# A change to a kernel

A Trainium2 kernel in raw Bass. Each change is traced through the code before it is run; then its result is given, and at the end why.

## The inputs

From the reference program:

~~~python
kernel_name = 'mk_macaron_d1_jaxref_r4_c7fbf4'
~~~

The reference program's inputs, by name, type and shape:

~~~text
L0_attn_hidden_states: float32 [8, 512, 256]
L0_attn_Wq: float32 [256, 256]
L0_attn_bq: float32 [256]
L0_attn_Wk: float32 [256, 256]
L0_attn_bk: float32 [256]
L0_attn_Wv: float32 [256, 256]
L0_attn_bv: float32 [256]
L0_ffn_gamma1: float32 [256]
L0_ffn_Wq: float32 [256, 256]
L0_ffn_bq: float32 [256]
L0_ffn_Wdown: float32 [256, 64]
L0_ffn_bdown: float32 [64]
L0_ffn_Wup: float32 [64, 512]
L0_ffn_bup: float32 [512]
L0_ffn_Wo: float32 [256, 256]
L0_ffn_bo: float32 [256]
L0_ffn_gamma2: float32 [256]
L0_ffn_Wg: float32 [256, 8]
L0_ffn_bg: float32 [8]
L0_ffn_We: float32 [8, 256, 256]
~~~

## The kernel

This version passes the check below. Parts that the changes do not touch are left out, as marked.

~~~python
from contextlib import ExitStack
import concourse.bass as bass
from concourse import mybir
F32 = mybir.dt.float32
F32R = mybir.dt.float32r
ALU = mybir.AluOpType
ACT = mybir.ActivationFunctionType
AX = mybir.AxisListType
P = 128
BANK = 512
LN_EPS = 1e-5
RMS_EPS = 1e-6
EXPAND = "VPAAVPAV"
THREE = ((0, 0), (1, 0), (0, 1))
RING = {"hT": ("hT_hi", "hT_lo"), "down": ("la_hi", "la_lo"), "q": ("q_turn",), "turn_probs": ("at",), "turn_out": ("out_turn",),
        "oT": ("oT_hi", "oT_lo"), "wo": ("x1",), "h2T": ("h2_hi", "h2_lo"), "gate": ("gate_copy",), "gateT": ("gate_sub",),
        "a_hT": ("a_hT_hi", "a_hT_lo"), "qk": ("part",), "v": ("v_out",)}
WIDE = {"kv": ("kv_turn",), "scores": ("top",), "attend": ("mult",)}
TAKEN = RING | WIDE
def attention_plan(B, NT, KC):
    plan = []
    put = lambda *piece: plan.append(piece)
    units = 2 * NT * B
# ... lines 24 to 49 left out
def all_steps(B, NT, KC):
    steps = {}
    units = 2 * NT * B
    def put(engine, ns, step, *after):
        steps[step] = (engine, ns, after)
# ... lines 55 to 57 left out
    for n, (landed, hi, lo) in enumerate(((5000, 450, 450), (7100, 650, 720), (9200, 1300, 4500), (10500, 650, 720),
                                          (13000, 650, 1300), (13500, 250, 250), (28500, 1900, 4200), (30500, 1900, 4200),
                                          (33000, 650, 1300), (34000, 650, 1300), (35000, 650, 1300))):
# ... lines 61 to 66 left out
    for s in range(2 * B):
# ... lines 68 to 76 left out
            put("DVE", 720, ("hT_lo", s, k), ("hT_hi", s, k))
        put("PE", 1400, ("down", s), ("hT_lo", s, KC - 1), ("kv", s - 1, 1), ("split_lo", 0))
        put("ACT", 690, ("la_hi", s), ("down", s))
        put("DVE", 760, ("la_lo", s), ("la_hi", s))
        for p in range(NT // 2):
            c = 2 * s + p
            put("PE", 1650, ("q", s, p), ("hT_lo", s, KC - 1), ("scores", c - 3), ("split_lo", 1), ("rest_lo", 2))
            put("DVE", 1160, ("q_turn", s, p), ("q", s, p))
            put("PE", 1400, ("kv", s, p), ("la_lo", s), ("values", units - 2 * NT - 1) if s >= B else None, *((f"expand_{w}", c - 3) for w in "VPA"),
                ("split_lo", 3), ("rest_lo", 2))
            put("DVE", 2200, ("kv_turn", s, p), ("kv", s, p))
            for w, engine, ns in (("V", "DVE", 1900), ("P", "POOL", 1450), ("A", "ACT", 2150)):
# ... lines 89 to 101 left out
            put("PE", 440, ("oT", s, k), ("out_turn", 2 * s + 1), ("wo", s - 1, 1))
            put("ACT", 600, ("oT_hi", s, k), ("oT", s, k))
            put("DVE", 680, ("oT_lo", s, k), ("oT_hi", s, k))
        put("POOL", 2300, ("x1_base", s), ("scaled", s), ("half", s - 1), ("xs2", s - 1), ("score", units - 1) if s >= B else ("rest_lo", 10))
        for p in range(NT // 2):
            put("PE", 1650, ("wo", s, p), ("oT_lo", s, KC - 1), ("x1_base", s), ("rest_lo", 4))
            put("DVE", 680, ("x1", s, p), ("wo", s, p))
            put("ACT", 1200, ("square", s, p), ("x1", s, p), ("h2T", s - 1, KC - 1))
        put("DVE", 300, ("mean", s), ("square", s, 1))
# ... lines 111 to 135 left out
    def planned(engine, ns, step, *after):
        put(engine, ns, step, line.get(engine), *after)
        line[engine] = step
# ... lines 139 to 142 left out
    for piece in opening + plan:
        add = planned if piece in plan else put
# ... lines 145 to 161 left out
            add("ACT", 690, ("part", b, n), ("qk", b, n))
        elif name == "v":
            n = piece[2]
            add("PE", 2050, ("v", b, n), ("a_hT_lo", b, KC - 1), ("values", 8 * (b - 1) - 1))
            add("ACT", 600, ("v_out", b, n), ("v", b, n))
        elif name == "score":
            add("PE", 1100, ("score", u), ("part", u // 8, 3), ("a_exp", u - 1, 1), ("add", B - 1, NT - 1, 2), ("y", B - 1, NT - 1, 3),
                ("wo", B - 1, 1))
        elif name == "max":
# ... lines 171 to 179 left out
        elif name == "normalise":
            add("POOL", 3870, ("normalise", u), ("inverse", u), ("values", u - 2), ("ysum", B - 1, NT - 1))
        elif name == "values":
            add("PE", 1000, ("values", u), ("normalise", u), ("v_out", u // 8, 1), ("a_add", u // NT - 1))
            if u % NT == NT - 1:
                add("ACT", 570, ("ct", u // NT), ("values", u))
        elif name == "finish":
# ... lines 187 to 189 left out
def all_orders(steps, B, units, hop=150):
    follow, left, last = {p: [] for p in steps}, {}, {}
    for p, (engine, ns, after) in steps.items():
        earlier = [q for q in dict.fromkeys((*after, last.get(p[0]))) if q in steps]
# ... lines 194 to 211 left out
    orders = {n: [] for n in engines}
# ... lines 213 to 215 left out
    bank_of, before, end, came = {}, {}, {}, {}
# ... lines 217 to 220 left out
    def banks(p):
        if p in kept:
            return kept[p][:1]
        if p[0] in WIDE:
            return (3,)
        if p[0] in RING:
            return (7,) if p[0] in ("a_hT", "qk", "v") and p[1] else (5, 6, 7)
        return ()
    def empty(bank):
        p = holder[bank]
        return 0 if p is None else end.get(kept[p][1] if p in kept else (TAKEN[p[0]][-1], *p[1:]), never)
    def possible(p):
        start = max(ready[steps[p][0]][p], free[steps[p][0]])
        return max(start, min((empty(b) for b in banks(p)), default=-hop) + hop)
    while len(end) < len(steps):
        now, engine = min((min((possible(p) for p in ready[n]), default=never), n) for n in engines)
# ... lines 237 to 254 left out
    def __init__(self, sem):
        self.sem, self.n = sem, 0
    def step(self, ins):
        self.n += 1
        ins.then_inc(self.sem, 1)
def macaron(nc, a, out):
    x_dram = a["L0_attn_hidden_states"]
    B, S, D = x_dram.shape
    NT = S // P
    KC = D // P
    L = a["L0_ffn_Wdown"].shape[1]
    E = a["L0_ffn_We"].shape[0]
    H, HD = 16, D // 16
    G = 8
    GD = D // G
    T4 = P // HD // 2
    NR = 32
    HALF = P // 2
    WIN = 3 * H
    HQ = P // GD
    NHG = G // HQ
    assert S == BANK and KC == 2 and 2 * L == P and T4 == 4 and HD == 16 and HQ == 4
    ctx = ExitStack()
    with ctx:
        def sem(name):
            return ctx.enter_context(nc.semaphore(name))
        def sbt(scope, name, shape, dt=F32):
            return scope.enter_context(nc.sbuf_tensor(name, shape, dt))
        psum = ctx.enter_context(nc.psum_tensor("psum", [P, 8, BANK], F32))
        X = sbt(ctx, "X", [P, B, NT, D])
        ident = sbt(ctx, "ident", [P, P])
        mask8 = sbt(ctx, "mask8", [P, 2 * T4])
        mask4 = sbt(ctx, "mask4", [P, T4])
        half_neg = sbt(ctx, "half_neg", [P, 8])
        row1 = sbt(ctx, "row1", [2, 1])
        ones2 = sbt(ctx, "ones2", [P, P], F32R)
        wq = sbt(ctx, "wq", [P, 2, KC, D], F32R)
        wo = sbt(ctx, "wo", [P, 2, KC, D], F32R)
        wd = sbt(ctx, "wd", [P, 2, KC, 2 * L], F32R)
        wu = sbt(ctx, "wu", [P, 2, 2 * D], F32R)
        wg = sbt(ctx, "wg", [P, 2, KC, E], F32R)
        we = sbt(ctx, "we", [P, 2, KC, E, D], F32R)
        BQ, BU, BO, BV = (0, D), (D, 2 * D), (3 * D, D), (4 * D, D)
        NB = 5 * D
        bias = sbt(ctx, "bias", [P, NB], F32R)
        gam = sbt(ctx, "gam", [P, 2, KC])
        bdn = sbt(ctx, "bdn", [P, 1])
        bgate = sbt(ctx, "bgate", [E, 1])
        abq = sbt(ctx, "abq", [P, 2, KC])
        l_x = [sem(f"l_x{b}") for b in range(B)]
        l_wd, l_gam1, l_bdn, l_wq, l_bias, l_wu = (sem("l_" + n) for n in ("wd", "gam1", "bdn", "wq", "bias", "wu"))
        l_wo, l_wg, l_gam2, l_bgate, l_abq = (sem("l_" + n) for n in ("wo", "wg", "gam2", "bgate", "abq"))
        l_we = [sem(f"l_we{k}") for k in range(KC)]
        l_aw = [sem(f"l_aw{n}") for n in range(3)]
        s_out = sem("s_out")
        dve_own, act_own, pool_own = (Chain(sem(n)) for n in ("dve_own", "act_own", "pool_own"))
        s_const, s_pad, s_consts_dve, s_hi, s_lo, s_rest = (
            sem(n) for n in ("s_const", "s_pad", "s_consts_dve", "s_hi", "s_lo", "s_rest"))
        (s_stat, s_rstd, s_var2, s_rms1, s_rs, s_xs) = (sem(n) for n in ("s_stat", "s_rstd", "s_var2", "s_rms1", "s_rs", "s_xs"))
        (s_hT, s_hT_hi, s_hT_lo, s_down, s_la_hi, s_la_lo) = (
            sem(n) for n in ("s_hT", "s_hT_hi", "s_hT_lo", "s_down", "s_la_hi", "s_la_lo"))
        s_q, s_q_turned, s_kv, s_kv_turned = (sem(n) for n in ("s_q", "s_q_turned", "s_kv", "s_kv_turned"))
        s_kvx = {w: sem("s_kvx" + w) for w in "VPA"}
        (s_score, s_sub, s_exp, s_rc, s_pT, s_at, s_attend, s_on) = (
            sem(n) for n in ("s_score", "s_sub", "s_exp", "s_rc", "s_pT", "s_at", "s_attend", "s_on"))
        s_onT, s_ot = sem("s_onT"), sem("s_ot")
        (s_oT, s_oT_hi, s_oT_lo, s_x1p, s_wo, s_x1, s_sq, s_ms, s_rms2, s_xh, s_xs2) = (
            sem(n) for n in ("s_oT", "s_oT_hi", "s_oT_lo", "s_x1p", "s_wo", "s_x1", "s_sq", "s_ms", "s_rms2", "s_xh", "s_xs2"))
        (s_h2T, s_h2_hi, s_h2_lo, s_gl, s_gT, s_gTT, s_gsub, s_gexp, s_gate) = (
            sem(n) for n in ("s_h2T", "s_h2_hi", "s_h2_lo", "s_gl", "s_gT", "s_gTT", "s_gsub", "s_gexp", "s_gate"))
        s_em, s_ev, s_y, s_xi = (sem(n) for n in ("s_em", "s_ev", "s_y", "s_xi"))
        (a_stat, a_rstd, a_xs, a_hT, a_hT_hi, a_hT_lo, a_qk, a_part, a_vm, a_v) = (
            sem(n) for n in ("a_stat", "a_rstd", "a_xs", "a_hT", "a_hT_hi", "a_hT_lo", "a_qk", "a_part",
                             "a_vm", "a_v"))
        (a_score, a_max, a_shift, a_exp, a_total, a_inv, a_norm, a_values, a_ct, a_ctT, a_add) = (
            sem(n) for n in ("a_score", "a_max", "a_shift", "a_exp", "a_total", "a_inv", "a_norm",
                             "a_values", "a_ct", "a_ctT", "a_add"))
        def product(e, out_ap, terms, opened=False):
            for n, (l, r) in enumerate(terms):
                ins = e.matmul(out_ap, l, r, start=(n == 0 and not opened), stop=(n == len(terms) - 1), skip_group_check=opened)
            return ins
        def open_with_bias(e, bank, at, times):
            lo, n = at
            e.matmul(psum[:, bank, 0:times * n].rearrange("p (t n) -> p t n", t=times), ones2[:, :],
                     bias[:, lo:lo + n].unsqueeze(1).to_broadcast([P, times, n]), start=True, stop=False, skip_group_check=True)
        def three(hl, i, w):
            cols = slice(i * P, (i + 1) * P)
            return [(hl[:, x, k, cols], w[:, y, k]) for k in range(KC) for x, y in THREE]
        NQ = S // 2
        HH = G // 2
        EXR = 3
        AW_ORDER = (1, 0, 2)
        units = 2 * NT * B
        orders, bank_of, held, _ = all_orders(all_steps(B, NT, KC), B, units)
        def sb(name, shape, dt=F32):
            return sbt(ctx, name, shape, dt)
# ... lines 351 to 353 left out
        xs = sb("xs", [P, NT, D])
        hT = sb("hT", [P, 2, KC, S], F32R)
        la = sb("la", [P, S], F32R)
        qc = [sb(f"qc{n}", [P, NR // 2, WIN]) for n in range(3)]
        kvcs = sb("kvcs", [P, 3, NR, 2, HD])
        kvc = [kvcs[:, n] for n in range(3)]
        kvx = [sb(f"kvx{n}", [P, NR, 2, T4, HD]) for n in range(2)]
        late = sb("late", [P, 11 * BANK])
        x1, xs2, y = (late[:, n * NT * D:(n + 1) * NT * D].rearrange("p (i d) -> p i d", i=NT) for n in range(3))
# ... lines 363 to 368 left out
        at = [sb(f"at{n}", [P, NR // 2, WIN]) for n in range(2)]
        oT = sb("oT", [P, 2, KC, S], F32R)
        ssq = [sb(f"ssq{n}", [P, NT]) for n in range(2)]
        rms = [sb(f"rms{n}", [P, NT]) for n in range(2)]
        h2 = [sb(f"h2{n}", [P, 2, KC, S], F32R) for n in range(2)]
# ... lines 374 to 378 left out
        we_raw = [X[:, 4 + 2 * k:6 + 2 * k].rearrange("p b i d -> p (b i d)").rearrange("p (e n) -> p e n", e=E) for k in range(KC)]
        stage = kvx[0][:, :, :, :, :].rearrange("p r w t d -> p (r w t d)")
        ends = [0]
        for n in (KC * 2 * L, KC * D, KC * D, 2 * D, NB):
            ends.append(ends[-1] + n)
        raw_d = stage[:, ends[0]:ends[1]].rearrange("p (k r l) -> p k r l", k=KC, r=2)
        raw_q = stage[:, ends[1]:ends[2]].rearrange("p (k n) -> p k n", k=KC)
        raw_o = stage[:, ends[2]:ends[3]].rearrange("p (k n) -> p k n", k=KC)
        raw_u = stage[:, ends[3]:ends[4]]
        raw_g = sb("raw_g", [P, KC, E])[:, :, :]
        raw_b = stage[0:2, ends[4]:ends[5]]
        spare = h2[1][0:2, :, :, :].rearrange("p x k t -> p (x k t)").bitcast(F32)
        bhi, ones2f = spare[:, 0:NB], spare[:, NB:NB + P]
        def flat(t):
            return t[:, :, :, :, :].rearrange("p a b c d -> p (a b c d)")
        def scores_at(t, lo):
            return flat(t)[:, lo:lo + NQ * G]
        aw = [sb(f"aw{n}", [P, 2, KC, D], F32R) for n in range(3)]
# ... lines 397 to 410 left out
        tiles_of = ([0, 1], [2, 3])
# ... lines 412 to 450 left out
        before = {p: freed_by(q) for p, q in held.items() if q}
        def windows(e, left, right, w):
            for a4 in range(4):
                for half in range(2):
                    for j in range(4):
                        pi = 4 * a4 + j
                        for u in range(2):
                            rows = slice(u * HALF, (u + 1) * HALF)
                            ins = e.matmul(psum[32 * j:32 * j + 32, 3 + u, a4 * HALF:(a4 + 1) * HALF],
                                           left[rows, pi, half * H:half * H + 2 * H], right[rows, 2 * pi + half, w, :, :],
                                           start=(half == 0), stop=(half == 1), skip_group_check=True)
            return ins
        def of(u):
            return u // (2 * NT), u // NT % 2, u % NT
        def it_of(u):
            return u % (2 * NT)
        def half_bank(u, half):
            return 2 if half else 4 * (u % 2)
        def all_heads(u):
            lo = 0 if u % 2 == 0 else 2
            return psum[:, lo:lo + 4, :].rearrange("p k (g n) -> p n (k g)", g=2)
        def heads(u, half):
            b0 = half_bank(u, half)
            return psum[:, b0:b0 + 2, :].rearrange("p k (g n) -> p n (k g)", g=2)
        def pe_program(e):
            for piece in orders["PE"]:
# ... lines 477 to 495 left out
                elif name == "q":
                    p = piece[2]
                    if k == 0 and p == 0:
                        e.wait_ge(s_consts_dve, 3)
                        e.wait_ge(s_lo, 2)
                        e.wait_ge(s_rest, 1)
                    e.wait_ge(s_hT_lo, 2 * k + 2)
                    open_with_bias(e, b, BQ, 2)
                    for i in (2 * p, 2 * p + 1):
                        ins = product(e, psum[:, b, (i % 2) * D:(i % 2 + 1) * D], three(hT, i, wq), True)
                    ins.then_inc(s_q, 1)
                elif name == "kv":
                    p = piece[2]
                    if k == 0 and p == 0:
                        e.wait_ge(s_lo, 3)
                        e.wait_ge(s_rest, 1)
                    e.wait_ge(s_la_lo, k + 1)
                    for i in (2 * p, 2 * p + 1):
                        terms = [(la[:, i * P:(i + 1) * P], wu[:, y_, :]) for y_ in (0, 1)]
                        open_with_bias(e, 3 + i % 2, BU, 1)
                        ins = product(e, psum[:, 3 + i % 2, :], terms, True)
                    ins.then_inc(s_kv, 1)
                elif name == "scores":
                    c = piece[1]
# ... lines 520 to 548 left out
                elif name == "wo":
                    p = piece[2]
                    if k == 0 and p == 0:
                        e.wait_ge(s_rest, 2)
                    e.wait_ge(s_oT_lo, 2 * k + 2)
                    open_with_bias(e, b, BO, 2)
                    for i in (2 * p, 2 * p + 1):
                        ins = product(e, psum[:, b, (i % 2) * D:(i % 2 + 1) * D], three(oT, i, wo), True)
                    ins.then_inc(s_wo, 1)
                elif name == "h2T":
                    kk = piece[2]
# ... lines 560 to 593 left out
                elif name == "qk":
# ... lines 595 to 599 left out
                    terms = [(aw[w][:, y_, k, hg * P:(hg + 1) * P], hT[:, x_, k, :]) for k in range(KC) for x_, y_ in THREE]
                    product(e, psum[:, bk, :], terms).then_inc(a_qk, 1)
                elif name == "v":
                    b, n = piece[1:]
                    if b == 0 and n == 0:
                        e.wait_ge(s_rest, 8)
                    open_with_bias(e, bk, BV, 2)
                    for c, i in enumerate(tiles_of[n]):
                        ins = product(e, psum[:, bk, c * D:(c + 1) * D], three(hT, i, aw[2]), True)
                    ins.then_inc(a_vm, 1)
                elif name == "score":
                    u = piece[1]
# ... lines 612 to 638 left out
                elif name == "values":
                    u = piece[1]
                    b, nq, m = of(u)
                    e.wait_ge(a_v, 2 * b + 2)
                    e.wait_ge(a_norm, u + 1)
                    if m == 0 and u:
                        e.wait_ge(a_add, u // NT)
                    for hg in range(NHG):
                        for j in range(HQ):
# ... lines 648 to 659 left out
        def by_half(t):
            return t[:, :].rearrange("p (a u t g) -> p a u t g", a=4, u=2, g=H)
        def by_group(u):
            return psum[:, 3 + u, 0:BANK // 2].rearrange("p (a t g) -> p a t g", a=4, g=H)
        def expand(e, c, who, emit):
            if c == 0:
                e.wait_ge(s_consts_dve, 1)
                e.wait_ge(s_lo, 3)
                e.wait_ge(s_rest, 2)
            elif c > 1:
                e.wait_ge(s_attend, c - 1)
            if c == 2 * B:
                e.wait_ge(a_norm, units)
            elif c == 2 * B + 1:
                e.wait_ge(a_values, units - 1)
            e.wait_ge(s_q_turned, c + 1)
            e.wait_ge(s_kv_turned, c + 1)
            for n, owner in enumerate(EXPAND):
                if owner == who:
                    rows, t4 = slice(n // T4 * NR // 2, (n // T4 + 1) * NR // 2), n % T4
                    ins = emit(kvx[c % 2][:, rows, :, t4, :].rearrange("p r w d -> p (r w) d"),
                               kvc[c % 3][:, rows, :, :].rearrange("p r w d -> p (r w) d"), mask4[:, t4:t4 + 1])
            ins.then_inc(s_kvx[who], 1)
        def dve_program(e):
            own = dve_own
            def split_lo(dst_lo, src, dst_hi, load, count, hi):
                e.wait_ge(load, count)
                e.wait_ge(s_hi, hi)
                e.tensor_tensor(dst_lo, src, dst_hi.bitcast(F32), ALU.subtract).then_inc(s_lo, 1)
            e.wait_ge(s_const, 1)
            own.step(e.tensor_reduce(mask8[:, :], ident[:, :].rearrange("p (t c) -> p t c", c=HD), AX.X, ALU.add))
            e.wait_ge(own.sem, own.n)
            e.tensor_tensor(mask4[:, :], mask8[:, 0:T4], mask8[:, T4:], ALU.add).then_inc(s_consts_dve, 1)
            e.tensor_copy(row1[:, :], ident[0:2, 1:2]).then_inc(s_consts_dve, 1)
            e.wait_ge(s_const, 3)
            e.tensor_copy(ones2[0:2, :], ones2f).then_inc(s_consts_dve, 1)
            e.tensor_scalar(neg_id[:, :], ident[:, :], -1.0, None, ALU.mult).then_inc(s_consts_dve, 1)
            for piece in orders["DVE"]:
                name, k = piece[0], piece[1]
# ... lines 699 to 737 left out
                elif piece == ("split_lo", 1):
                    split_lo(wq[:, 1], raw_q, wq[:, 0], l_wq, 16, 2)
                elif piece == ("split_lo", 3):
                    split_lo(wu[:, 1], raw_u, wu[:, 0], l_wu, 32, 4)
                elif name == "hT_lo":
                    kk = piece[2]
                    e.wait_ge(s_hT_hi, 2 * k + kk + 1)
# ... lines 745 to 927 left out
        def act_program(e):
            own = act_own
            def split_hi(dst, src, load, count):
                e.wait_ge(load, count)
                e.activation(dst, src, ACT.Copy).then_inc(s_hi, 1)
            e.preload_act_table_set("natural_log_exp_and_others")
            for piece in orders["ACT"]:
# ... lines 935 to 939 left out
                elif piece == ("split_hi", 1):
                    split_hi(wq[:, 0], raw_q, l_wq, 16)
                elif piece == ("split_hi", 2):
                    split_hi(bhi.bitcast(F32R), raw_b, l_bias, 128)
                elif piece == ("split_hi", 3):
                    split_hi(wu[:, 0], raw_u, l_wu, 32)
                elif piece == ("split_hi", 4):
# ... lines 947 to 966 left out
                elif name == "la_hi":
                    if k == 0:
                        e.wait_ge(l_bdn, 32)
                    if k:
                        e.wait_ge(s_kv, 2 * k)
                    e.wait_ge(s_down, k + 1)
                    e.activation(la[:, :], psum[:, b, :], ACT.Identity, bias=bdn[:, 0:1]).then_inc(s_la_hi, 1)
                elif name == "expand_A":
                    expand(e, k, "A", lambda o, src, m_: e.activation(o, src, ACT.Copy, scale=m_))
                elif name == "exp":
                    c = piece[1]
# ... lines 978 to 1098 left out
        def pool_program(e):
            own = pool_own
            def rest_lo(dst_lo, src, dst_hi, load, hi):
                e.wait_ge(load, 16)
                e.wait_ge(s_hi, hi)
                e.tensor_tensor(dst_lo, src, dst_hi.bitcast(F32), ALU.subtract).then_inc(s_rest, 1)
            own.step(e.memset(ident[:, :], 0.0))
            e.wait_ge(own.sem, own.n)
            e.affine_select(out=ident[:, :], in_=ident[:, :], compare_op=ALU.not_equal, fill=1.0, base=0,
                            pattern=[[-1, P]], channel_multiplier=1).then_inc(s_const, 1)
            own.step(e.memset(half_neg[:, :], -0.5))
            e.memset(ones2f, 1.0).then_inc(s_const, 1)
            e.memset(ones2[:, :].bitcast(F32), 0.0).then_inc(s_const, 1)
            e.memset(bias[:, :].bitcast(F32), 0.0).then_inc(s_const, 1)
            for q in qc:
                e.memset(q[:, :, H:2 * H], 0.0).then_inc(s_pad, 1)
            for q in at:
                e.memset(q[:, :, H:2 * H], 0.0).then_inc(s_pad, 1)
            for piece in orders["POOL"]:
# ... lines 1118 to 1125 left out
                elif piece == ("rest_lo", 2):
                    e.wait_ge(s_hi, 3)
                    e.wait_ge(s_consts_dve, 2)
                    own.step(e.tensor_scalar(bhi.bitcast(F32R), bhi, row1[:, 0:1], 1.0, ALU.mult, ALU.mult))
                    e.wait_ge(own.sem, own.n)
                    e.wait_ge(s_const, 4)
                    e.tensor_tensor(bias[0:2, :], raw_b, bhi, ALU.subtract).then_inc(s_rest, 1)
                elif piece == ("rest_lo", 4):
                    rest_lo(wo[:, 1], raw_o, wo[:, 0], l_wo, 5)
# ... lines 1135 to 1155 left out
                    expand(e, k, "P", lambda o, src, m_: e.tensor_scalar(o, src, m_, 1.0, ALU.mult, ALU.mult))
                elif name == "x1_base":
# ... lines 1158 to 1165 left out
                    for i in range(NT):
                        ins = e.tensor_scalar(x1[:, i, :], X[:, s, i, :], r[:, 0, i:i + 1], nm[:, 1, i:i + 1],
                                              ALU.mult, ALU.add)
                    ins.then_inc(s_x1p, 1)
                elif name == "rms2":
                    e.wait_ge(s_ms, k + 1)
                    e.tensor_tensor(rms[k % 2][:, :], rms[k % 2][:, :], half_neg[:, 0:NT], ALU.pow).then_inc(s_rms2, 1)
# ... lines 1173 to 1182 left out
                elif name == "a_rstd":
# ... lines 1184 to 1190 left out
                    own.step(e.tensor_tensor(a_rs[:, 0, :], a_rs[:, 1, :], half_neg[:, 0:NT], ALU.pow))
                    e.wait_ge(own.sem, own.n)
                    e.tensor_tensor(a_rs[:, 2, :], a_rs[:, 2, :], a_rs[:, 0, :], ALU.mult).then_inc(a_rstd, 1)
                elif name == "normalise":
                    u = piece[1]
                    e.wait_ge(a_inv, u + 1)
                    if u >= 2:
# ... lines 1198 to 1201 left out
        def load_x(e, b):
            e.dma_start(X[:, b, :, :], x_dram[b].rearrange("(p i) d -> p i d", i=NT)).then_inc(l_x[b], 16)
        def sp_program(e):
# ... lines 1205 to 1211 left out
                e.dma_start(bdn[r * L:(r + 1) * L, :],
                            a["L0_ffn_bdown"].rearrange("(n o) -> n o", o=1)).then_inc(l_bdn, 16)
            e.dma_start(raw_q, a["L0_ffn_Wq"].rearrange("(k c) n -> c k n", c=P)).then_inc(l_wq, 16)
            for (lo, n), name in ((BQ, "L0_ffn_bq"), (BU, "L0_ffn_bup"), (BO, "L0_ffn_bo"), (BV, "L0_attn_bv")):
                for r in range(2):
                    e.dma_start(raw_b[r:r + 1, lo:lo + n], a[name].rearrange("(o n) -> o n", o=1)).then_inc(l_bias, 16)
            for r in range(2):
                e.dma_start(raw_u[r * L:(r + 1) * L, :], a["L0_ffn_Wup"]).then_inc(l_wu, 16)
            load_x(e, 1)
            e.dma_start(raw_o, a["L0_ffn_Wo"].rearrange("(k c) n -> c k n", c=P)).then_inc(l_wo, 16)
            e.dma_start(raw_g, a["L0_ffn_Wg"].rearrange("(k c) n -> c k n", c=P)).then_inc(l_wg, 16)
            e.dma_start(gam[:, 1, :], a["L0_ffn_gamma2"].rearrange("(k c) -> c k", c=P),
                        allow_slow_non_contiguous=True).then_inc(l_gam2, 16)
            e.dma_start(bgate[:, :], a["L0_ffn_bg"].rearrange("(n o) -> n o", o=1)).then_inc(l_bgate, 16)
            for n, name in enumerate(("L0_attn_bq", "L0_attn_bk")):
                e.dma_start(abq[:, n, :], a[name].rearrange("(k c) -> c k", c=P),
                            allow_slow_non_contiguous=True).then_inc(l_abq, 16)
            for b in range(2, 4):
                load_x(e, b)
# ... lines 1231 to 1243 left out
            def _(e):
                pe_program(e)
            @block.vector
            def _(e):
                dve_program(e)
            @block.scalar
            def _(e):
                act_program(e)
            @block.gpsimd
            def _(e):
                pool_program(e)
            @block.sync
            def _(e):
                sp_program(e)
_INS = ["L0_attn_hidden_states", "L0_attn_Wq", "L0_attn_bq", "L0_attn_Wk", "L0_attn_bk", "L0_attn_Wv", "L0_attn_bv",
        "L0_ffn_gamma1", "L0_ffn_Wq", "L0_ffn_bq", "L0_ffn_Wdown", "L0_ffn_bdown", "L0_ffn_Wup", "L0_ffn_bup",
        "L0_ffn_Wo", "L0_ffn_bo", "L0_ffn_gamma2", "L0_ffn_Wg", "L0_ffn_bg", "L0_ffn_We"]
def kernel(**inputs):
# ... lines 1262 to 1266 left out
    for name in _INS:
        v = _np.ascontiguousarray(inputs[name])
        arrays[f"in_{name}"] = v
        aps[name] = nc.dram_tensor(f"in_{name}", v.shape, mybir.dt.from_np(v.dtype), kind="ExternalInput").ap()
    shape = arrays["in_L0_attn_hidden_states"].shape
    out = nc.dram_tensor("out", shape, F32, kind="ExternalOutput").ap()
# ... lines 1273 to 1276 left out
~~~

## The check

Each version is built for the chip and then run in the instruction-level simulator with its race detector on. The run must end, and the outputs must be finite and agree with the reference within bounds. A version can fail by a data race, a semaphore race, a deadlock, NaN or inf, wrong values, a read of memory that it has not written, or a refusal by the build. The simulator fills memory that was never written with NaN and refuses most reads of bytes that still belong to an earlier tile.

## Change 1, to the kernel above

~~~diff
--- before.py
+++ after.py
@@ -12,7 +12,7 @@
 RMS_EPS = 1e-6
 EXPAND = "VPAAVPAV"
 THREE = ((0, 0), (1, 0), (0, 1))
-RING = {"hT": ("hT_hi", "hT_lo"), "down": ("la_hi", "la_lo"), "q": ("q_turn",), "turn_probs": ("at",), "turn_out": ("out_turn",),
+RING = {"hT": ("hT_hi", "hT_lo"), "down": ("la_hi", "la_one", "la_lo"), "q": ("q_turn",), "turn_probs": ("at",), "turn_out": ("out_turn",),
         "oT": ("oT_hi", "oT_lo"), "wo": ("x1",), "h2T": ("h2_hi", "h2_lo"), "gate": ("gate_copy",), "gateT": ("gate_sub",),
         "a_hT": ("a_hT_hi", "a_hT_lo"), "qk": ("part",), "v": ("v_out",)}
 WIDE = {"kv": ("kv_turn",), "scores": ("top",), "attend": ("mult",)}
@@ -77,12 +77,13 @@
             put("DVE", 720, ("hT_lo", s, k), ("hT_hi", s, k))
         put("PE", 1400, ("down", s), ("hT_lo", s, KC - 1), ("kv", s - 1, 1), ("split_lo", 0))
         put("ACT", 690, ("la_hi", s), ("down", s))
+        put("ACT", 690, ("la_one", s), ("la_hi", s))
         put("DVE", 760, ("la_lo", s), ("la_hi", s))
         for p in range(NT // 2):
             c = 2 * s + p
             put("PE", 1650, ("q", s, p), ("hT_lo", s, KC - 1), ("scores", c - 3), ("split_lo", 1), ("rest_lo", 2))
             put("DVE", 1160, ("q_turn", s, p), ("q", s, p))
-            put("PE", 1400, ("kv", s, p), ("la_lo", s), ("values", units - 2 * NT - 1) if s >= B else None, *((f"expand_{w}", c - 3) for w in "VPA"),
+            put("PE", 930, ("kv", s, p), ("la_lo", s), ("la_one", s), ("values", units - 2 * NT - 1) if s >= B else None, *((f"expand_{w}", c - 3) for w in "VPA"),
                 ("split_lo", 3), ("rest_lo", 2))
             put("DVE", 2200, ("kv_turn", s, p), ("kv", s, p))
             for w, engine, ns in (("V", "DVE", 1900), ("P", "POOL", 1450), ("A", "ACT", 2150)):
@@ -102,9 +103,9 @@
             put("PE", 440, ("oT", s, k), ("out_turn", 2 * s + 1), ("wo", s - 1, 1))
             put("ACT", 600, ("oT_hi", s, k), ("oT", s, k))
             put("DVE", 680, ("oT_lo", s, k), ("oT_hi", s, k))
-        put("POOL", 2300, ("x1_base", s), ("scaled", s), ("half", s - 1), ("xs2", s - 1), ("score", units - 1) if s >= B else ("rest_lo", 10))
+        put("POOL", 4900, ("x1_base", s), ("scaled", s), ("half", s - 1), ("xs2", s - 1), ("score", units - 1) if s >= B else ("rest_lo", 10))
         for p in range(NT // 2):
-            put("PE", 1650, ("wo", s, p), ("oT_lo", s, KC - 1), ("x1_base", s), ("rest_lo", 4))
+            put("PE", 1420, ("wo", s, p), ("oT_lo", s, KC - 1), ("x1_base", s), ("rest_lo", 4))
             put("DVE", 680, ("x1", s, p), ("wo", s, p))
             put("ACT", 1200, ("square", s, p), ("x1", s, p), ("h2T", s - 1, KC - 1))
         put("DVE", 300, ("mean", s), ("square", s, 1))
@@ -162,8 +163,9 @@
             add("ACT", 690, ("part", b, n), ("qk", b, n))
         elif name == "v":
             n = piece[2]
-            add("PE", 2050, ("v", b, n), ("a_hT_lo", b, KC - 1), ("values", 8 * (b - 1) - 1))
+            add("PE", 1420, ("v", b, n), ("a_hT_lo", b, KC - 1), ("values", 8 * (b - 1) - 1))
             add("ACT", 600, ("v_out", b, n), ("v", b, n))
+            add("POOL", 1300, ("v_bias", b, n), ("v_out", b, n))
         elif name == "score":
             add("PE", 1100, ("score", u), ("part", u // 8, 3), ("a_exp", u - 1, 1), ("add", B - 1, NT - 1, 2), ("y", B - 1, NT - 1, 3),
                 ("wo", B - 1, 1))
@@ -180,7 +182,7 @@
         elif name == "normalise":
             add("POOL", 3870, ("normalise", u), ("inverse", u), ("values", u - 2), ("ysum", B - 1, NT - 1))
         elif name == "values":
-            add("PE", 1000, ("values", u), ("normalise", u), ("v_out", u // 8, 1), ("a_add", u // NT - 1))
+            add("PE", 1000, ("values", u), ("normalise", u), ("v_bias", u // 8, 1), ("a_add", u // NT - 1))
             if u % NT == NT - 1:
                 add("ACT", 570, ("ct", u // NT), ("values", u))
         elif name == "finish":
@@ -286,7 +288,7 @@
         mask8 = sbt(ctx, "mask8", [P, 2 * T4])
         mask4 = sbt(ctx, "mask4", [P, T4])
         half_neg = sbt(ctx, "half_neg", [P, 8])
-        row1 = sbt(ctx, "row1", [2, 1])
+        row1 = sbt(ctx, "row1", [HALF + 2, 1])
         ones2 = sbt(ctx, "ones2", [P, P], F32R)
         wq = sbt(ctx, "wq", [P, 2, KC, D], F32R)
         wo = sbt(ctx, "wo", [P, 2, KC, D], F32R)
@@ -294,16 +296,17 @@
         wu = sbt(ctx, "wu", [P, 2, 2 * D], F32R)
         wg = sbt(ctx, "wg", [P, 2, KC, E], F32R)
         we = sbt(ctx, "we", [P, 2, KC, E, D], F32R)
-        BQ, BU, BO, BV = (0, D), (D, 2 * D), (3 * D, D), (4 * D, D)
-        NB = 5 * D
-        bias = sbt(ctx, "bias", [P, NB], F32R)
+        bias = sbt(ctx, "bias", [P, D], F32R)
+        b_out = sbt(ctx, "b_out", [P, D])
+        b_val = sbt(ctx, "b_val", [P, D])
+        KVB = slice(HALF, HALF + 2)
         gam = sbt(ctx, "gam", [P, 2, KC])
         bdn = sbt(ctx, "bdn", [P, 1])
         bgate = sbt(ctx, "bgate", [E, 1])
         abq = sbt(ctx, "abq", [P, 2, KC])
         l_x = [sem(f"l_x{b}") for b in range(B)]
         l_wd, l_gam1, l_bdn, l_wq, l_bias, l_wu = (sem("l_" + n) for n in ("wd", "gam1", "bdn", "wq", "bias", "wu"))
-        l_wo, l_wg, l_gam2, l_bgate, l_abq = (sem("l_" + n) for n in ("wo", "wg", "gam2", "bgate", "abq"))
+        l_wo, l_wg, l_gam2, l_bgate, l_abq, l_bout, l_bval = (sem("l_" + n) for n in ("wo", "wg", "gam2", "bgate", "abq", "bout", "bval"))
         l_we = [sem(f"l_we{k}") for k in range(KC)]
         l_aw = [sem(f"l_aw{n}") for n in range(3)]
         s_out = sem("s_out")
@@ -313,6 +316,7 @@
         (s_stat, s_rstd, s_var2, s_rms1, s_rs, s_xs) = (sem(n) for n in ("s_stat", "s_rstd", "s_var2", "s_rms1", "s_rs", "s_xs"))
         (s_hT, s_hT_hi, s_hT_lo, s_down, s_la_hi, s_la_lo) = (
             sem(n) for n in ("s_hT", "s_hT_hi", "s_hT_lo", "s_down", "s_la_hi", "s_la_lo"))
+        s_la_one = sem("s_la_one")
         s_q, s_q_turned, s_kv, s_kv_turned = (sem(n) for n in ("s_q", "s_q_turned", "s_kv", "s_kv_turned"))
         s_kvx = {w: sem("s_kvx" + w) for w in "VPA"}
         (s_score, s_sub, s_exp, s_rc, s_pT, s_at, s_attend, s_on) = (
@@ -323,6 +327,7 @@
         (s_h2T, s_h2_hi, s_h2_lo, s_gl, s_gT, s_gTT, s_gsub, s_gexp, s_gate) = (
             sem(n) for n in ("s_h2T", "s_h2_hi", "s_h2_lo", "s_gl", "s_gT", "s_gTT", "s_gsub", "s_gexp", "s_gate"))
         s_em, s_ev, s_y, s_xi = (sem(n) for n in ("s_em", "s_ev", "s_y", "s_xi"))
+        a_vb = sem("a_vb")
         (a_stat, a_rstd, a_xs, a_hT, a_hT_hi, a_hT_lo, a_qk, a_part, a_vm, a_v) = (
             sem(n) for n in ("a_stat", "a_rstd", "a_xs", "a_hT", "a_hT_hi", "a_hT_lo", "a_qk", "a_part",
                              "a_vm", "a_v"))
@@ -333,10 +338,9 @@
             for n, (l, r) in enumerate(terms):
                 ins = e.matmul(out_ap, l, r, start=(n == 0 and not opened), stop=(n == len(terms) - 1), skip_group_check=opened)
             return ins
-        def open_with_bias(e, bank, at, times):
-            lo, n = at
-            e.matmul(psum[:, bank, 0:times * n].rearrange("p (t n) -> p t n", t=times), ones2[:, :],
-                     bias[:, lo:lo + n].unsqueeze(1).to_broadcast([P, times, n]), start=True, stop=False, skip_group_check=True)
+        def open_with_bias(e, bank):
+            e.matmul(psum[:, bank, :].rearrange("p (t n) -> p t n", t=2), ones2[:, :],
+                     bias[:, :].unsqueeze(1).to_broadcast([P, 2, D]), start=True, stop=False, skip_group_check=True)
         def three(hl, i, w):
             cols = slice(i * P, (i + 1) * P)
             return [(hl[:, x, k, cols], w[:, y, k]) for k in range(KC) for x, y in THREE]
@@ -354,6 +358,7 @@
         xs = sb("xs", [P, NT, D])
         hT = sb("hT", [P, 2, KC, S], F32R)
         la = sb("la", [P, S], F32R)
+        la_one = sb("la_one", [HALF + 2, S], F32R)
         qc = [sb(f"qc{n}", [P, NR // 2, WIN]) for n in range(3)]
         kvcs = sb("kvcs", [P, 3, NR, 2, HD])
         kvc = [kvcs[:, n] for n in range(3)]
@@ -379,16 +384,17 @@
         we_raw = [X[:, 4 + 2 * k:6 + 2 * k].rearrange("p b i d -> p (b i d)").rearrange("p (e n) -> p e n", e=E) for k in range(KC)]
         stage = kvx[0][:, :, :, :, :].rearrange("p r w t d -> p (r w t d)")
         ends = [0]
-        for n in (KC * 2 * L, KC * D, KC * D, 2 * D, NB):
+        for n in (KC * 2 * L, KC * D, KC * D, 2 * D, 2 * D):
             ends.append(ends[-1] + n)
         raw_d = stage[:, ends[0]:ends[1]].rearrange("p (k r l) -> p k r l", k=KC, r=2)
         raw_q = stage[:, ends[1]:ends[2]].rearrange("p (k n) -> p k n", k=KC)
         raw_o = stage[:, ends[2]:ends[3]].rearrange("p (k n) -> p k n", k=KC)
         raw_u = stage[:, ends[3]:ends[4]]
         raw_g = sb("raw_g", [P, KC, E])[:, :, :]
-        raw_b = stage[0:2, ends[4]:ends[5]]
-        spare = h2[1][0:2, :, :, :].rearrange("p x k t -> p (x k t)").bitcast(F32)
-        bhi, ones2f = spare[:, 0:NB], spare[:, NB:NB + P]
+        raw_b = stage[0:2, ends[4]:ends[4] + D]
+        raw_kvb = stage[KVB, ends[4]:ends[5]]
+        spare = [h2[1][rows, :, :, :].rearrange("p x k t -> p (x k t)").bitcast(F32) for rows in (slice(0, 2), KVB)]
+        bhi, ones2f, kvbhi = spare[0][:, 0:D], spare[0][:, D:D + P], spare[1][:, 0:2 * D]
         def flat(t):
             return t[:, :, :, :, :].rearrange("p a b c d -> p (a b c d)")
         def scores_at(t, lo):
@@ -500,7 +506,7 @@
                         e.wait_ge(s_lo, 2)
                         e.wait_ge(s_rest, 1)
                     e.wait_ge(s_hT_lo, 2 * k + 2)
-                    open_with_bias(e, b, BQ, 2)
+                    open_with_bias(e, b)
                     for i in (2 * p, 2 * p + 1):
                         ins = product(e, psum[:, b, (i % 2) * D:(i % 2 + 1) * D], three(hT, i, wq), True)
                     ins.then_inc(s_q, 1)
@@ -509,11 +515,13 @@
                     if k == 0 and p == 0:
                         e.wait_ge(s_lo, 3)
                         e.wait_ge(s_rest, 1)
+                        e.wait_ge(s_const, 5)
+                    e.wait_ge(s_la_one, k + 1)
                     e.wait_ge(s_la_lo, k + 1)
                     for i in (2 * p, 2 * p + 1):
-                        terms = [(la[:, i * P:(i + 1) * P], wu[:, y_, :]) for y_ in (0, 1)]
-                        open_with_bias(e, 3 + i % 2, BU, 1)
-                        ins = product(e, psum[:, 3 + i % 2, :], terms, True)
+                        terms = [(la[:, i * P:(i + 1) * P], wu[:, 0, :]),
+                                 (la_one[:, i * P:(i + 1) * P], wu[0:HALF + 2, 1, :])]
+                        ins = product(e, psum[:, 3 + i % 2, :], terms)
                     ins.then_inc(s_kv, 1)
                 elif name == "scores":
                     c = piece[1]
@@ -551,9 +559,8 @@
                     if k == 0 and p == 0:
                         e.wait_ge(s_rest, 2)
                     e.wait_ge(s_oT_lo, 2 * k + 2)
-                    open_with_bias(e, b, BO, 2)
                     for i in (2 * p, 2 * p + 1):
-                        ins = product(e, psum[:, b, (i % 2) * D:(i % 2 + 1) * D], three(oT, i, wo), True)
+                        ins = product(e, psum[:, b, (i % 2) * D:(i % 2 + 1) * D], three(oT, i, wo))
                     ins.then_inc(s_wo, 1)
                 elif name == "h2T":
                     kk = piece[2]
@@ -603,9 +610,8 @@
                     b, n = piece[1:]
                     if b == 0 and n == 0:
                         e.wait_ge(s_rest, 8)
-                    open_with_bias(e, bk, BV, 2)
                     for c, i in enumerate(tiles_of[n]):
-                        ins = product(e, psum[:, bk, c * D:(c + 1) * D], three(hT, i, aw[2]), True)
+                        ins = product(e, psum[:, bk, c * D:(c + 1) * D], three(hT, i, aw[2]))
                     ins.then_inc(a_vm, 1)
                 elif name == "score":
                     u = piece[1]
@@ -639,7 +645,7 @@
                 elif name == "values":
                     u = piece[1]
                     b, nq, m = of(u)
-                    e.wait_ge(a_v, 2 * b + 2)
+                    e.wait_ge(a_vb, 2 * b + 2)
                     e.wait_ge(a_norm, u + 1)
                     if m == 0 and u:
                         e.wait_ge(a_add, u // NT)
@@ -690,7 +696,8 @@
             own.step(e.tensor_reduce(mask8[:, :], ident[:, :].rearrange("p (t c) -> p t c", c=HD), AX.X, ALU.add))
             e.wait_ge(own.sem, own.n)
             e.tensor_tensor(mask4[:, :], mask8[:, 0:T4], mask8[:, T4:], ALU.add).then_inc(s_consts_dve, 1)
-            e.tensor_copy(row1[:, :], ident[0:2, 1:2]).then_inc(s_consts_dve, 1)
+            own.step(e.tensor_copy(row1[0:2, :], ident[0:2, 1:2]))
+            e.tensor_copy(row1[KVB, :], ident[KVB, HALF + 1:HALF + 2]).then_inc(s_consts_dve, 1)
             e.wait_ge(s_const, 3)
             e.tensor_copy(ones2[0:2, :], ones2f).then_inc(s_consts_dve, 1)
             e.tensor_scalar(neg_id[:, :], ident[:, :], -1.0, None, ALU.mult).then_inc(s_consts_dve, 1)
@@ -738,7 +745,12 @@
                 elif piece == ("split_lo", 1):
                     split_lo(wq[:, 1], raw_q, wq[:, 0], l_wq, 16, 2)
                 elif piece == ("split_lo", 3):
-                    split_lo(wu[:, 1], raw_u, wu[:, 0], l_wu, 32, 4)
+                    e.wait_ge(s_consts_dve, 2)
+                    e.wait_ge(s_hi, 3)
+                    own.step(e.tensor_scalar(kvbhi.bitcast(F32R), kvbhi, row1[KVB, 0:1], None, ALU.mult))
+                    e.wait_ge(own.sem, own.n)
+                    own.step(e.tensor_tensor(wu[KVB, 1, :], raw_kvb, kvbhi, ALU.subtract))
+                    split_lo(wu[0:HALF, 1], raw_u[0:HALF, :], wu[0:HALF, 0], l_wu, 32, 4)
                 elif name == "hT_lo":
                     kk = piece[2]
                     e.wait_ge(s_hT_hi, 2 * k + kk + 1)
@@ -940,7 +952,9 @@
                 elif piece == ("split_hi", 1):
                     split_hi(wq[:, 0], raw_q, l_wq, 16)
                 elif piece == ("split_hi", 2):
-                    split_hi(bhi.bitcast(F32R), raw_b, l_bias, 128)
+                    e.wait_ge(l_bias, 64)
+                    e.activation(bhi.bitcast(F32R), raw_b, ACT.Copy)
+                    e.activation(kvbhi.bitcast(F32R), raw_kvb, ACT.Copy).then_inc(s_hi, 1)
                 elif piece == ("split_hi", 3):
                     split_hi(wu[:, 0], raw_u, l_wu, 32)
                 elif piece == ("split_hi", 4):
@@ -971,6 +985,10 @@
                         e.wait_ge(s_kv, 2 * k)
                     e.wait_ge(s_down, k + 1)
                     e.activation(la[:, :], psum[:, b, :], ACT.Identity, bias=bdn[:, 0:1]).then_inc(s_la_hi, 1)
+                elif name == "la_one":
+                    if k == 0:
+                        e.wait_ge(s_const, 5)
+                    e.activation(la_one[0:HALF, :], psum[0:HALF, b, :], ACT.Identity, bias=bdn[0:HALF, 0:1]).then_inc(s_la_one, 1)
                 elif name == "expand_A":
                     expand(e, k, "A", lambda o, src, m_: e.activation(o, src, ACT.Copy, scale=m_))
                 elif name == "exp":
@@ -1110,6 +1128,7 @@
             e.memset(ones2f, 1.0).then_inc(s_const, 1)
             e.memset(ones2[:, :].bitcast(F32), 0.0).then_inc(s_const, 1)
             e.memset(bias[:, :].bitcast(F32), 0.0).then_inc(s_const, 1)
+            e.memset(la_one[:, :].bitcast(F32), 1.0).then_inc(s_const, 1)
             for q in qc:
                 e.memset(q[:, :, H:2 * H], 0.0).then_inc(s_pad, 1)
             for q in at:
@@ -1126,7 +1145,7 @@
                 elif piece == ("rest_lo", 2):
                     e.wait_ge(s_hi, 3)
                     e.wait_ge(s_consts_dve, 2)
-                    own.step(e.tensor_scalar(bhi.bitcast(F32R), bhi, row1[:, 0:1], 1.0, ALU.mult, ALU.mult))
+                    own.step(e.tensor_scalar(bhi.bitcast(F32R), bhi, row1[0:2, 0:1], 1.0, ALU.mult, ALU.mult))
                     e.wait_ge(own.sem, own.n)
                     e.wait_ge(s_const, 4)
                     e.tensor_tensor(bias[0:2, :], raw_b, bhi, ALU.subtract).then_inc(s_rest, 1)
@@ -1166,7 +1185,12 @@
                     for i in range(NT):
                         ins = e.tensor_scalar(x1[:, i, :], X[:, s, i, :], r[:, 0, i:i + 1], nm[:, 1, i:i + 1],
                                               ALU.mult, ALU.add)
-                    ins.then_inc(s_x1p, 1)
+                    own.step(ins)
+                    if k == 0:
+                        e.wait_ge(l_bout, 16)
+                    e.wait_ge(own.sem, own.n)
+                    e.tensor_tensor(x1[:, :, :], x1[:, :, :], b_out[:, :].unsqueeze(1).to_broadcast([P, NT, D]),
+                                    ALU.add).then_inc(s_x1p, 1)
                 elif name == "rms2":
                     e.wait_ge(s_ms, k + 1)
                     e.tensor_tensor(rms[k % 2][:, :], rms[k % 2][:, :], half_neg[:, 0:NT], ALU.pow).then_inc(s_rms2, 1)
@@ -1191,6 +1215,13 @@
                     own.step(e.tensor_tensor(a_rs[:, 0, :], a_rs[:, 1, :], half_neg[:, 0:NT], ALU.pow))
                     e.wait_ge(own.sem, own.n)
                     e.tensor_tensor(a_rs[:, 2, :], a_rs[:, 2, :], a_rs[:, 0, :], ALU.mult).then_inc(a_rstd, 1)
+                elif name == "v_bias":
+                    b, n = piece[1:]
+                    rows = v[b % 2][:, tiles_of[n][0]:tiles_of[n][-1] + 1, :]
+                    if b == 0 and n == 0:
+                        e.wait_ge(l_bval, 16)
+                    e.wait_ge(a_v, 2 * b + n + 1)
+                    e.tensor_tensor(rows, rows, b_val[:, :].unsqueeze(1).to_broadcast([P, 2, D]), ALU.add).then_inc(a_vb, 1)
                 elif name == "normalise":
                     u = piece[1]
                     e.wait_ge(a_inv, u + 1)
@@ -1212,9 +1243,9 @@
                 e.dma_start(bdn[r * L:(r + 1) * L, :],
                             a["L0_ffn_bdown"].rearrange("(n o) -> n o", o=1)).then_inc(l_bdn, 16)
             e.dma_start(raw_q, a["L0_ffn_Wq"].rearrange("(k c) n -> c k n", c=P)).then_inc(l_wq, 16)
-            for (lo, n), name in ((BQ, "L0_ffn_bq"), (BU, "L0_ffn_bup"), (BO, "L0_ffn_bo"), (BV, "L0_attn_bv")):
-                for r in range(2):
-                    e.dma_start(raw_b[r:r + 1, lo:lo + n], a[name].rearrange("(o n) -> o n", o=1)).then_inc(l_bias, 16)
+            for r in range(2):
+                e.dma_start(raw_b[r:r + 1, :], a["L0_ffn_bq"].rearrange("(o n) -> o n", o=1)).then_inc(l_bias, 16)
+                e.dma_start(raw_kvb[r:r + 1, :], a["L0_ffn_bup"].rearrange("(o n) -> o n", o=1)).then_inc(l_bias, 16)
             for r in range(2):
                 e.dma_start(raw_u[r * L:(r + 1) * L, :], a["L0_ffn_Wup"]).then_inc(l_wu, 16)
             load_x(e, 1)
@@ -1222,6 +1253,8 @@
             e.dma_start(raw_g, a["L0_ffn_Wg"].rearrange("(k c) n -> c k n", c=P)).then_inc(l_wg, 16)
             e.dma_start(gam[:, 1, :], a["L0_ffn_gamma2"].rearrange("(k c) -> c k", c=P),
                         allow_slow_non_contiguous=True).then_inc(l_gam2, 16)
+            e.dma_start(b_out[:, :], a["L0_ffn_bo"].rearrange("(o n) -> o n", o=1).to_broadcast([P, D])).then_inc(l_bout, 16)
+            e.dma_start(b_val[:, :], a["L0_attn_bv"].rearrange("(o n) -> o n", o=1).to_broadcast([P, D])).then_inc(l_bval, 16)
             e.dma_start(bgate[:, :], a["L0_ffn_bg"].rearrange("(n o) -> n o", o=1)).then_inc(l_bgate, 16)
             for n, name in enumerate(("L0_attn_bq", "L0_attn_bk")):
                 e.dma_start(abq[:, n, :], a[name].rearrange("(k c) -> c k", c=P),
~~~

### Trace

1. The hunks in diff order:
- `RING["down"]` gains `la_one`. `all_steps` gains an ACT step `la_one` and a POOL step `v_bias`, new durations, and a `v_bias` dependency for `values`.
- `row1` grows to 66 rows. `bias` shrinks to `[P, D]`; `b_out`, `b_val` and `KVB = slice(64, 66)` appear.
- New semaphores are `l_bout`, `l_bval`, `s_la_one` and `a_vb`.
- `open_with_bias` now serves only `q`. A new tensor `la_one` is `[66, S]` F32R. `stage` and `spare` are laid out again.
- PE: `q`, `kv`, `wo`, `v` and `values`. DVE: `row1` and `split_lo 3`. ACT: `split_hi 2` and `la_one`. POOL: one memset, `rest_lo 2`, `x1_base` and `v_bias`. SP: the bias loads.

2. Space. `bias` falls from 1280 to 256 floats, which is -4096 bytes per partition. `b_out` and `b_val` add 2048 and `la_one` adds 512 floats, 2048 bytes. The net is 0, and `row1` keeps its 4 bytes per partition. `stage` has 32*2*4*16 = 4096 floats. `ends` becomes 0, 256, 768, 1280, 1792, 2304, which fits. `spare` has 2048 floats per row; it needs 256+128 in rows 0:2 and 512 in rows 64:66. Space is closed.

3. Algebra of `kv`. Are the products and the bias still complete? Before, `la` times `wu[:, 0]` plus `la` times `wu[:, 1]` gave (hi+lo)(whi+wlo), plus the bias. Now the first term is unchanged. The second takes rows 0:64 of `la_one`, the rounded hi, times wlo, plus rows 64 and 65, which are 1.0, times `wu[64:66, 1, :]`. Only lo times wlo is lost, which `THREE` also drops for the other products. `K = 66` matches on both operands, and both start at partition 0.

4. Bias rows. `row1[KVB]` is `ident[64:66, 65:66]` = 0, 1. `kvbhi` times it is 0 in row 64 and hi in row 65. `raw_kvb - kvbhi` is the bias, rounded on writing to F32R, in row 64 and its remainder in row 65. Their sum is the bias. Rows 0:2 of `bias` follow the same pattern with `row1[0:2]`.

5. Ordering in `split_lo 3`. ACT waits `l_bias` 64; SP sends 2*2 = 4 DMAs of 16 each, so 64 is the full count. ACT then writes `bhi` and `kvbhi`, with one increment on the second. The Trainium skill's PSUM page makes the ScalarE queue strict FIFO, so the later completion covers the first write. DVE waits `s_hi` 3, steps the multiply, waits `own.n`, subtracts, then runs the old split with `s_lo`. PE waits `s_lo` 3 and the DVE subtract lies before that increment. All inputs of the subtract start at partition 64. The dependency adds no cycle, since that piece already waited for `s_hi` 4.

6. Unwritten rows. `wu[66:128, 1]` is no longer written. The only printed reader is `wu[0:HALF + 2, 1, :]`, which stops at row 65. No unwritten read follows.

7. Reuse of staging bytes. `expand` at c = 0 overwrites `kvx[0]`, which is `stage`. It waits `s_lo` 3 and `s_rest` 2. The last reader of `raw_kvb` is the DVE subtract ahead of the third `s_lo`; the reader of `raw_b` is ahead of the first `s_rest`. Closed by those waits.

8. `la_one` contents. POOL increments `s_const` for the affine select 1, `ones2f` 2, `ones2` 3, `bias` 4 and `la_one` 5. ACT at k = 0 and PE at the first `kv` both wait 5. The older waits of 3 and 4 keep their meaning, because the new memset comes after them. For k = 1, could ACT overwrite rows still read by `kv(0, 1)`? `la_hi` waits `s_kv` 2, and `la_one` depends on `la_hi` on the same ACT queue, so it issues later. A middle trip, k = 5, waits 10 the same way. PE waits `s_la_one` k+1 before each `kv`.

9. PSUM of `down`. Do `la_one` on ACT and `la_lo` on DVE meet in one bank? `la_one` reads partitions 0:64, quadrants 0 and 1. `la_lo` must leave rows 0:64 of `la` as hi, so it should work on 64:128; its body is left out. The Trainium skill's PSUM page says that different quadrants of a bank may be accessed together. On that reading there is no conflict.

10. Release of the `down` bank. The planner's `empty` uses `TAKEN[...][-1]`, which stays `la_lo`, and `la_lo` does not wait for `la_one`. Does the next PE writer of that bank wait for `la_one`? `before` comes from `freed_by`, which is left out, as is the placement code in `all_orders`. `kv(s, 0)` waits `s_la_one`, so any PE writer after it is ordered. A ring piece placed between the end of `la_lo` and `kv(s, 0)` would depend on `freed_by` or on a later ACT result. For s = 0, `q(0, 0)` and `q(0, 1)` can take the other two of banks 5, 6 and 7 before `kv`. This remains possible, not shown.

11. `wo` and `v` without the opening matmul. Each half-bank group starts with `start=True`. The second start clears the bits of the whole bank, but the first group is already complete and only its data is read later. `kv` has one group per bank, 3 and 4. The values stand.

12. `x1_base`. Four `tensor_scalar` writes are followed by `own.step(ins)` and a wait on `own.n`, then the in-place add with `b_out`. `l_bout` 16 is one DMA. `s_x1p` now sits on the last add, so DVE sees the biased base. The bias reaches x1 once, since the `wo` product no longer has it.

13. `v_bias`. `v_out` raises `a_v`; POOL waits 2b+n+1, which is 1 and 2 for b = 0 and 7 and 8 for b = 3. It adds over `rows` of `[P, 2, D]`, tiles 0:2 or 2:4, and raises `a_vb`. `values` waits 2b+2. Rewriting of `v` two sequences later is planned behind `values`, which includes `a_vb`. The `planned` chain puts `v_bias` at the plan place of `v`, so it needs nothing later than `v` itself does. No cycle appears. GpSimd operands are all in SBUF.

14. Weighing. No printed line breaks values, coverage or liveness. The riskiest new access is the `la_one` read of the `down` bank. In the printed code it is closed by `e.wait_ge(s_la_one, k + 1)` in `kv`, for every PE writer placed after it. If a ring piece slips in before and `freed_by` names only `s_la_lo`, a data race is the likely failure. The forecast is a pass, with that residue.

Verdict before the run: it passes the check (chance of passing: 62 in 100).

### Result

The version failed with a data race.

~~~text
PsumBankConflict: PSUM bank conflict (core 0): PE WRITE(psum) and the earlier Activation READ(psum) both use PSUM bank 5, partitions 0-31, and nothing orders them: the earlier instruction is Activation instruction #752 and engine PE is only synchronized with Activation instructions through #751.
Prior Instruction I-16585 : ACT Activation out=[dt.float32r@la_one_set:[[512, 64], [1, 512]]] in=[dt.float32@psum_set+2560:[[4096, 64], [1, 512]], dt.float32@bdn_set:[[1, 64], [1, 1]], 1, 0] func=ActivationFunctionType.Identity  update:S[s_la_one]++1
Current Instruction I-7201 :  PE Matmult wait:S[s_oT_lo]>=18 out=[dt.float32@psum_set+2560:[[4096, 128], [1, 256]]] in=[dt.float32r@wo_set:[[1024, 128], [1, 256]], dt.float32r@oT_set+256:[[2048, 128], [1, 128]]] start_tensor_calc=True stop_tensor_calc=False tile_size=(128, 128) tile_position=(0, 0) 
~~~

## Trying a fix

Step 10 found it: `wo` (8, 1), its wait `s_oT_lo>=18`, reuses bank 5 knowing Activation only through #751; #752 is `la_one`, likely of s = 9. A repair can place that read before the bank's release; issuing it before `la_hi` lets `la_lo` cover both.

~~~diff
--- before.py
+++ after.py
@@ -13,5 +13,5 @@
 EXPAND = "VPAAVPAV"
 THREE = ((0, 0), (1, 0), (0, 1))
-RING = {"hT": ("hT_hi", "hT_lo"), "down": ("la_hi", "la_one", "la_lo"), "q": ("q_turn",), "turn_probs": ("at",), "turn_out": ("out_turn",),
+RING = {"hT": ("hT_hi", "hT_lo"), "down": ("la_one", "la_hi", "la_lo"), "q": ("q_turn",), "turn_probs": ("at",), "turn_out": ("out_turn",),
         "oT": ("oT_hi", "oT_lo"), "wo": ("x1",), "h2T": ("h2_hi", "h2_lo"), "gate": ("gate_copy",), "gateT": ("gate_sub",),
         "a_hT": ("a_hT_hi", "a_hT_lo"), "qk": ("part",), "v": ("v_out",)}
@@ -77,6 +77,6 @@
             put("DVE", 720, ("hT_lo", s, k), ("hT_hi", s, k))
         put("PE", 1400, ("down", s), ("hT_lo", s, KC - 1), ("kv", s - 1, 1), ("split_lo", 0))
-        put("ACT", 690, ("la_hi", s), ("down", s))
-        put("ACT", 690, ("la_one", s), ("la_hi", s))
+        put("ACT", 690, ("la_one", s), ("down", s))
+        put("ACT", 690, ("la_hi", s), ("la_one", s))
         put("DVE", 760, ("la_lo", s), ("la_hi", s))
         for p in range(NT // 2):
@@ -980,13 +980,12 @@
                     e.activation(hT[:, 0, kk, :], psum[:, b, :], ACT.Copy, scale=gam[:, 0, kk:kk + 1]).then_inc(s_hT_hi, 1)
                 elif name == "la_hi":
+                    e.activation(la[:, :], psum[:, b, :], ACT.Identity, bias=bdn[:, 0:1]).then_inc(s_la_hi, 1)
+                elif name == "la_one":
                     if k == 0:
                         e.wait_ge(l_bdn, 32)
+                        e.wait_ge(s_const, 5)
                     if k:
                         e.wait_ge(s_kv, 2 * k)
                     e.wait_ge(s_down, k + 1)
-                    e.activation(la[:, :], psum[:, b, :], ACT.Identity, bias=bdn[:, 0:1]).then_inc(s_la_hi, 1)
-                elif name == "la_one":
-                    if k == 0:
-                        e.wait_ge(s_const, 5)
                     e.activation(la_one[0:HALF, :], psum[0:HALF, b, :], ACT.Identity, bias=bdn[0:HALF, 0:1]).then_inc(s_la_one, 1)
                 elif name == "expand_A":
~~~

`la_one` now reads the bank first, after the moved waits, and `la_hi` follows on the same engine. `la_lo` likely waits for `s_la_hi`, so its completion covers both reads and the release through `la_lo` is sound. No count or space changes. The planner delays `la_hi` and `la_lo` and may choose other banks and orders, which could show a second fault; the left-out `freed_by` and `la_lo` bodies are the residue. Chance of passing: 84 in 100.

The patched version passed the check.

The pass agrees with a release of `down`'s bank that now covers `la_one`; the patched version was not run on a chip. The patch cures the fault and keeps the change. It gives up the overlap of `la_one` with `la_lo`, and `la_hi` comes one activation later. A wait for `s_la_one` in `la_lo` could do the same, but that body is left out. That `la_lo` waits for `s_la_hi` was a guess at it.

## Why change 1 failed

The next writer of a planned bank must be ordered after every reader of it, for instance through the step that frees the bank or through another wait, its own or an earlier one on its engine. `empty` looks only at `TAKEN[p[0]][-1]`, which is `la_lo`. The body of `freed_by`, which sets the waits, is left out; the message, in which PE is ordered only through #751, agrees with a wait that does not cover `la_one`. `down` of s + 1 needs `kv` of s but not `wo` of s, so a late `wo` can take the bank before `kv` of s + 1 waits for `s_la_one`. Before the change only `la_hi` and `la_lo` read the bank, and `la_lo` is planned after `la_hi`.

A chip is exposed too: the order is missing in the program. The Trainium skill's PSUM page says that an overlap of a TensorE write and a ScalarE read in one bank and quadrant raises `PSUM_COLLISION` and mostly gives the reader wrong data.

The trace in hindsight. Step 10 reached the place and left it open. It noted that `la_lo` "does not wait for `la_one`", then tested only s = 0 with `q(0, 0)` and `q(0, 1)`, and left the rest "possible, not shown". Step 14 called the read closed by `kv` "for every PE writer placed after it", which leaves out the writers placed before it. It named that residue and the data race correctly, yet forecast a pass without looking for such a writer. The printed `put` lines allow one: `wo` of s names neither `kv` nor `la_one` of s + 1.

Step 9's quadrant argument concerns ACT against DVE and could not settle a later PE write, which covers all partitions. The trace named no second fault, and the patched version passed with only the order of `la_one` and `la_hi` changed.

To carry over. When a change adds a reader of a planned PSUM bank, check that the step whose completion frees the bank is ordered after that reader, or that every next writer waits for the reader in another way. Try every writer that can be issued before the first wait on the new semaphore, those of the previous iteration included.
